# A change to a kernel

A Trainium2 kernel in raw Bass. Each change is traced through the code before it is run; then its result is given, and at the end why.

## The inputs

From the reference program:

~~~python
kernel_name = 'mk_decoder_preln_d1_seqx_r4_e86fe8'
~~~

The reference program's inputs, by name, type and shape:

~~~text
x: float32 [16, 256, 512]
fside_S2_0: float32 [256]
ctx_2048: float32 [16, 256, 512]
L0_attn_w_qkv: float32 [1536, 512]
L0_attn_w_proj: float32 [512, 512]
L0_xattn_k: float32 [32, 512]
L0_ffn_gate_w: float32 [512, 1536]
L0_ffn_up_w: float32 [512, 1536]
L0_ffn_down_w: float32 [1536, 512]
L0_ffn_gate_scale: float32 [1536]
L0_ffn_up_scale: float32 [1536]
L0_ffn_down_scale: float32 [512]
~~~

## The kernel

This version passes the check below. Parts that the changes do not touch are left out, as marked.

~~~python
from contextlib import ExitStack
import concourse.bass as bass
from concourse import mybir
F32 = mybir.dt.float32
F16 = mybir.dt.float16
BF16 = mybir.dt.bfloat16
I16 = mybir.dt.int16
I32 = mybir.dt.int32
ALU = mybir.AluOpType
ACT = mybir.ActivationFunctionType
AXIS = mybir.AxisListType
P = 128
# ... lines 13 to 22 left out
    def wait_ge(self, sem, value):
        if value > self.seen.get(sem, 0):
            self.eng.wait_ge(sem, value)
            self.seen[sem] = value
# ... lines 27 to 34 left out
class Banks:
    def __init__(self, tiles):
        self.tiles, self.n, self.freed, self.of = tiles, 0, [None] * len(tiles), {}
    def take(self, key, waits, released_by):
        i = self.n % len(self.tiles)
        self.n += 1
        if self.freed[i] is not None:
            waits.wait_ge(*self.freed[i])
        self.freed[i] = released_by
        self.of[key] = self.tiles[i]
        return self.tiles[i]
def decoder_kernel(nc, x, skip, ctx_in, w_qkv, w_proj, k_turned, w_gate, w_up, w_down,
                   gate_scale, up_scale, down_scale, x1_dram, wq8_dram, out):
    V, S, G, T, Y = nc.vector, nc.scalar, nc.gpsimd, nc.tensor, nc.sync
    B, N, C = x.shape
    HEADS, D = 16, C // 16
    CB = C // P
    NT = N // P
    M_HEADS, M_POS = k_turned.shape[0], N // k_turned.shape[0]
# ... lines 54 to 66 left out
    NX, NPACK, NP = 8, 3, 3
    HIGH_ON_ACT = (1, 2, 3, 4, 5, 6, 7)
    with ExitStack() as ctx:
# ... lines 70 to 73 left out
        def signal(name):
            return ctx.enter_context(nc.semaphore(name))
# ... lines 76 to 85 left out
        skips = sb(ctx, "skips", [P, M_HEADS, M_POS], F32)
        GROUP = 4
# ... lines 88 to 98 left out
        misc1 = Banks(misc_tiles + [pb(part1, "misc2", [P, 512], F32)])
# ... lines 100 to 137 left out
        GROUPS = M_HEADS // GROUP
        MT = B * M_POS
        L = C
        LB = L // P
# ... lines 142 to 144 left out
        misc2 = Banks(misc_tiles)
# ... lines 146 to 153 left out
        c_sb = q("c_sb", [P, L], F32)
        hankel = q("hankel", [P, L], F32)
        toep = [q(f"toep{i}", [P, L], F32) for i in range(2)]
        cT = [q(f"cT{i}", [P, LB, MT], F32) for i in range(2)]
        x_grp = [q(f"x_grp{i}", [P, GROUP, C], F32) for i in range(3)]
        v_sb = q("v_sb", [P, L], F32)
        planes = q("planes", [P, 2, L], I16)
        vT = q("vT", [P, LB, MT], F32)
# ... lines 162 to 171 left out
        oT = [q(f"oT{i}", [P, LB, MT], F32) for i in range(2)]
# ... lines 173 to 185 left out
        x1_head = x1_dram.rearrange("(b h i) c -> h b i c", h=M_HEADS, i=M_POS)
        out_head = out.rearrange("b (h i) c -> h b i c", h=M_HEADS)
        ctx_head = ctx_in.rearrange("b (h i) c -> h b i c", h=M_HEADS)
# ... lines 189 to 209 left out
        high_act, high_dve, low_done = signal("p_high_act"), signal("p_high_dve"), signal("p_low")
        pv_pe, pv_out = signal("pv_pe"), signal("pv_out")
        o_mult, omax_done, ostep_done, oscale_done = signal("o_mult"), signal("omax"), signal("ostep"), signal("oscale")
        o_sum, o_round, c2_done = signal("o_sum"), signal("o_round"), signal("c2")
        oqT_pe, oqT_done = signal("oqT_pe"), signal("oqT")
        proj_pe, x1_done = signal("proj_pe"), signal("x1")
        fw_in, fw_stored = signals("fw_in", 2), signal("fw_stored")
        fw_mask, fw_pow_done, fw_scaled, fw_added, fw_taken = (signal("fw_mask"), signal("fw_pow"), signal("fw_scaled"),
                                                               signal("fw_added"), signal("fw_taken"))
        m_xin, m_cin, m_tin = signals("m_xin", GROUP), signal("m_cin"), signal("m_tin")
# ... lines 220 to 226 stand in the diff
        m_own, m_sh, m_shc = signal("m_own"), signal("m_sh"), signal("m_shc")
        m_y, m_zm, m_z, m_o, m_x2 = signal("m_y"), signal("m_zm"), signal("m_z"), signal("m_o"), signal("m_x2")
        gate_up_in, down_in = signal("gate_up_in"), signal("down_in")
        d_in = signals("d_in", 2)
        d_pow_done, d_added, d_taken = signal("d_pow"), signal("d_added"), signal("d_taken")
        mx_done, mall_done, bound_done = signal("mx"), signal("mall"), signal("bound")
        f_var, f_rstd, f_shift, f_n, f_nh, f_nl = (signal("f_var"), signal("f_rstd"), signal("f_shift"),
                                                   signal("f_n"), signal("f_nh"), signal("f_nl"))
        f_turned = signal("f_turned")
        f_tr, f_T, f_gu, f_silu, f_fuse = signal("f_tr"), signal("f_T"), signal("f_gu"), signal("f_silu"), signal("f_fuse")
# ... lines 237 to 274 left out
        def high_done(n):
            b, p = divmod(n, PAIRS)
            if p in HIGH_ON_ACT:
                return high_act, b * len(HIGH_ON_ACT) + HIGH_ON_ACT.index(p) + 1
            other = [i for i in range(PAIRS) if i not in HIGH_ON_ACT]
            return high_dve, b * len(other) + other.index(p) + 1
# ... lines 281 to 310 left out
        HEAD_STEPS = 2 * LB
# ... lines 312 to 315 left out
        MIX_STEPS = M_HEADS * HEAD_STEPS
        ALL_STEPS = UNIT_AT + (GROUPS - 1) * GROUP_STEPS + UNIT_STEPS
        DOWN_ORDER = [(t, half) for j in range(0, GROUP, 2) for half in range(2) for t in (j, j + 1)]
        DOWN_END = [2 * IB + DOWN_ORDER.index((t, 1)) for t in range(GROUP)]
# ... lines 320 to 323 left out
                return (y_bank + gu_tiles + [shared_bank])[n % 6]
            return y_bank[n % 2]
        def n_shared(h, s):
            return SHARED_STEPS * (h - SHARED_FROM) + s + 1
        def row_of(h, s):
            return SHARED_ROWS[s // 2]
        SCALE_DOWN_AT = 20
        def groups(g, begin, steps):
            for gi in range(GROUPS):
                k = g - begin - gi * GROUP_STEPS
# ... lines 334 to 342 stand in the diff
            return 4 if h < GROUP else 3
        DOWN_AT, DOWN_PACE = 3, 3
        def turned(n):
            return 16 * 2 * GROUP * n
        def down_block(g, at):
            ib, k = divmod(g - DOWN_AT - at, DOWN_PACE)
            return ib if k == 0 and 0 <= ib < IB else None
        def on_gpsimd(h):
            return 1 <= h < GROUP
        def kv_counts(heads):
            more = sum(2 for h in range(heads) if on_gpsimd(h))
            return 2 * heads - more, 2 * heads + more
# ... lines 355 to 359 left out
        def tensor_program(tensor):
            w = Waits(tensor)
            def turn_weights(i):
                for ob in range(WB):
                    freed = (wT_act, 2 * i + ob // 2 + 1) if ob % 2 == 0 else (wT_dve, 2 * i + ob // 2 + 1)
                    w.wait_ge(const_done, C_BASE)
                    bank = misc1.take(("wT", i, ob), w, freed)[:].bitcast(BF16)
# ... lines 367 to 370 left out
            def weight_total(pieces, use):
                n = len(pieces)
                bank = misc1.take(("wtot", use), w, (wscale_done, use + 1))
# ... lines 374 to 376 left out
            def spread_c(b):
                bank = misc1.take(("cbc", b), w, (cbc_done, b + 1))
# ... lines 379 to 383 left out
            def turn_xq(b, j):
                w.wait_ge(xround_done, NT * (b + 1))
                bank = misc1.take(("xqT", b, j), w, (xqT_done, 2 * b + j + 1))
# ... lines 387 to 391 left out
            def multiply_qk(b, g2):
                qk, g0 = g2 // 2, (g2 % 2) * 2
                bank = misc1.take(("qk", b, g2), w, (qk_scaled, 4 * b + g2 + 1))
# ... lines 395 to 402 left out
            def multiply_v(b, t):
                bank = misc1.take(("v", b, t), w, (v_low, 2 * b + t + 1))
# ... lines 405 to 424 left out
            def turn_max(use):
                bank = misc1.take(("mT", use), w, (mT_low, use + 1))
# ... lines 427 to 468 left out
            def turn_oq(b, t):
                w.wait_ge(o_round, NT * b + t + 1)
                bank = misc1.take(("oqT", b, t), w, (oqT_done, 2 * b + t + 1))
# ... lines 472 to 474 left out
            def project_out(b, t):
                bank = misc1.take(("proj", b, t), w, (x1_done, out_count(b, t)))
# ... lines 477 to 482 left out
            def turn_c(h, banks):
                bank = banks.take(("cT", h), w, (m_cT, h + 1))
                w.wait_ge(m_cin, 16 * (h + 1))
                for lb in range(LB):
                    made = T.transpose(bank[:, lb * P:(lb + 1) * P], c_sb[:, lb * P:(lb + 1) * P], ident[:])
# ... lines 488 to 502 left out
            bank = misc1.take("tab", w, (tab_done, 1))
            w.wait_ge(rows_in, 32)
            T.transpose(bank[:, 0:2 * IB], rows_s[:], ident[0:2 * IB, 0:2 * IB]).then_inc(tab_pe, 1)
            for t in STEPS:
# ... lines 507 to 512 left out
                for b, k in batches(t, FINISH, 14):
                    if b < B - 2:
                        if k in OUT_TURN_AT:
                            turn_oq(b, OUT_TURN_AT.index(k))
                        if k in OUT_AT:
                            project_out(b, OUT_AT.index(k))
                    elif b == B - 2:
                        if k in NEXT_TURN_AT:
                            turn_oq(b, NEXT_TURN_AT.index(k))
# ... lines 522 to 529 left out
                for b, k in project_steps(t):
                    if k < 4:
                        multiply_qk(b, k)
                    elif k in V_AT:
                        multiply_v(b, V_AT.index(k))
# ... lines 535 to 545 left out
            misc2.freed[:] = misc1.freed[:2]
            w.wait_ge(*misc1.freed[2])
            w.wait_ge(max_done, B * PAIRS)
            def turn_v(h):
                bank = misc2.take(("vT", h), w, (m_vT, h + 1))
                w.wait_ge(m_v, h + 1)
                for lb in range(LB):
                    made = T.transpose(bank[:, lb * P:(lb + 1) * P], v_sb[:, lb * P:(lb + 1) * P], ident[:])
                made.then_inc(m_vtr, 1)
            def prepare(h, k):
                if k == 2 and 0 < h < C_TURNED_FROM:
                    turn_c(h, misc2)
                if k == 3 and h < V_TURNED_FROM:
# ... lines 559 to 572 left out
            def mix(h, s):
# ... lines 574 to 583 left out
                elif lb == 0:
                    made = T.matmul(to, tap(h, 0), keys_values(h, 0, half), start=True, stop=True)
                elif lb == 2:
                    w.wait_ge(m_own, 2 * (h - SHARED_FROM) + 1)
                    made = T.matmul(to, toep_own[:, 0, :], keys_values(h, 1, half), start=True, stop=True)
                elif lb == 1:
                    w.wait_ge(m_own, 2 * (h - SHARED_FROM) + 2)
                    made = T.matmul(to, toep_own[:, 2, :], keys_values(h, 2, half), start=True, stop=True)
                else:
                    T.matmul(to, toep_own[:, 1, :], keys_values(h, 0, half), start=True, stop=False)
# ... lines 594 to 600 stand in the diff
                made.then_inc(m_o, 1)
            def turn_fn(gi, cb):
                bank = misc2.take(("fT", gi, cb), w, (f_T, cb + 1))
                bb = bank[:].bitcast(F16).rearrange("p (s n) -> p s n", s=2)
                w.wait_ge(f_nh, GROUP * (gi + 1))
                w.wait_ge(f_nl, GROUP * (gi + 1))
                for part, src in ((0, fnh), (1, fnl)):
                    for t in range(GROUP):
                        made = T.transpose(bb[:, part, t * P:(t + 1) * P], src[:, t, cb * P:(cb + 1) * P], ident_h[:])
                made.then_inc(f_tr, 1)
            def gate_up(gi, ib, which):
# ... lines 612 to 617 left out
                bank = gu.take(("gu", gi, ib, which), w, freed)
# ... lines 619 to 623 left out
            def down(gi, t, second):
                w.wait_ge(d_taken, IB)
                n = IB * (gi + 1) if second else IB * gi + IB // 2 + 1
                if not second:
                    gu.take(("down", gi, t), w, (f_y, GROUP * gi + t + 1))
# ... lines 629 to 631 left out
                for ib in range(IB // 2 + 1, IB) if second else range(IB // 2 + 1):
                    for part, src in ((0, fuH[:, ib, :]), (1, fuL[ib])):
                        made = T.matmul(bank[:], src[:, t * P:(t + 1) * P], wd[:, ib, :],
                                        start=ib == 0 and part == 0, stop=ib == IB - 1 and part == 1)
                if second:
                    made.then_inc(f_down, 1)
            gu.freed[:] = [(m_zm, 2 * LB * GROUP)] * 3
            for k in range(PREPARE_STEPS):
                prepare(0, k)
            part1_done(w)
            for g in range(ALL_STEPS):
                h, s = divmod(g, HEAD_STEPS)
                if g < MIX_STEPS:
# ... lines 645 to 651 stand in the diff
                        turn_fn(gi, 2 * (k - 5))
                        turn_fn(gi, 2 * (k - 5) + 1)
                for gi, u in groups(g, UNIT_AT, UNITS):
                    if u < 2 * IB:
                        gate_up(gi, u // 2, u % 2)
                    else:
                        t, second = DOWN_ORDER[u - 2 * IB]
                        down(gi, t, second == 1)
                if h < M_HEADS - 1:
                    prepare(h + 1, s)
        def vector_program(vector):
            w = Waits(vector)
            chain = Chain(w, vec_step)
            def stats_in(b):
                xs, sm = x_sb[b % NX], small[b % 4]
# ... lines 667 to 670 left out
                for t in range(NT):
                    chain.wait()
                    chain.step(V.bn_stats(stats[:, t, :], xs[:, t, :]))
# ... lines 674 to 687 left out
            def magnitude(i):
                w.wait_ge(wraw_in[i], 16)
                V.tensor_reduce(out=wsums[:, i:i + 1], in_=wraw[i][:], op=ALU.add, axis=AXIS.XY,
                                apply_absolute_value=True).then_inc(wsum_done, 1)
            def weight_scale(n, at, use):
                w.wait_ge(wtot_pe, use + 1)
                bank = misc1.of["wtot", use]
                chain.step(V.tensor_reduce(out=ws[:, at:at + 1], in_=bank[:, 0:n], op=ALU.add, axis=AXIS.X))
# ... lines 696 to 699 left out
            def ternary(i):
# ... lines 701 to 706 left out
                dst, o_first = (wqkvT, i * C) if i < 3 else (wprojT, 0)
                for ob in range(1, WB, 2):
                    w.wait_ge(wtr_pe, WB * i + ob + 1)
                    src = misc1.of["wT", i, ob][:].bitcast(BF16)[:, 0:CB * P].rearrange("p (c o) -> p c o", c=CB)
                    V.tensor_copy(dst[:, :, o_first + ob * P:o_first + (ob + 1) * P], src).then_inc(wT_dve, 1)
# ... lines 712 to 758 left out
            def finish(b, k):
# ... lines 760 to 762 left out
                if k == 0:
# ... lines 764 to 766 left out
                    chain.step(V.tensor_tensor(raw[:, 0, :, 0:D], raw[:, 0, :, 0:D], raw[:, 0, :, VW:VW + D], ALU.add))
# ... lines 768 to 786 left out
            def add_out(b, t):
                xs, c2 = x_sb[b % NX], osmalls[b % 2][:, NT * 3:NT * 4]
                w.wait_ge(proj_pe, out_count(b, t))
                V.scalar_tensor_tensor(out=xs[:, t, :], in0=misc1.of["proj", b, t][:], scalar=c2[:, t:t + 1],
                                       in1=xs[:, t, :], op0=ALU.mult, op1=ALU.add).then_inc(x1_done, 1)
            def finish_last():
# ... lines 793 to 798 left out
                chain.step(V.tensor_tensor(raw[:, 0, :, 0:D], raw[:, 0, :, 0:D], raw[:, 0, :, VW:VW + D], ALU.add))
# ... lines 800 to 867 left out
            for t in STEPS:
# ... lines 869 to 880 left out
                for b, k in project_steps(t):
                    if 1 <= k < 5:
                        scale_qk(b, k - 1)
                    if k in V_SPLIT_AT:
                        split_v(b, V_SPLIT_AT.index(k))
# ... lines 886 to 902 left out
            def prepare(h, k):
                xs, sm = x_grp[h // GROUP % 3][:, h % GROUP, :], mstat[h % 2]
                mean, var, rstd, shift = (sm[:, 6 + j:7 + j] for j in range(4))
                if k == 0:
# ... lines 907 to 911 left out
                    chain.step(V.bn_stats(sm[:, 0:6], xs))
# ... lines 913 to 915 left out
                    V.tensor_scalar(rstd, var, EPS, None, ALU.add).then_inc(m_var, 1)
# ... lines 917 to 920 left out
                if k in (4, 5) and not on_gpsimd(h):
                    lb = k - 4
                    w.wait_ge(m_cT, h + 1)
                    w.wait_ge(m_vT, h + 1)
                    if h >= 2:
                        w.wait_ge(m_y, 2 * LB * (h - 1))
                    V.tensor_tensor(
                        kv[LB * (h % 2) + lb][:],
                        vT[:, lb, :].rearrange("p (b i) -> p b i", b=B).unsqueeze(2).broadcast_to([P, B, M_POS, M_POS]),
                        cT[h % 2][:, lb, :].rearrange("p (b j) -> p b j", b=B).unsqueeze(3).broadcast_to([P, B, M_POS, M_POS]),
                        ALU.mult).then_inc(m_kv, 1)
            def sum_skip(h):
# ... lines 933 to 935 left out
                V.tensor_reduce(out=g_skip[:], in_=kv_skip[:], op=ALU.add, axis=AXIS.X).then_inc(m_g, 1)
            def weigh_sum(n):
# ... lines 938 to 941 left out
                w.wait_ge(m_cT, h + 1)
                bank = row_bank(n)
                y = bank[:].rearrange("p (b j i) -> p b j i", b=HB, i=M_POS)
                weight = cT[h % 2][:, lb, own].rearrange("p (b i) -> p b i", b=HB).unsqueeze(2).broadcast_to([P, HB, M_POS, M_POS])
                if h >= SHARED_FROM and lb > 0:
                    for step, part in enumerate({1: (1, 2), 2: (0, 1), 3: (0, 2)}[lb]):
                        w.wait_ge(m_shc, n_shared(h, 2 * part + half))
                        op = ALU.subtract if lb == 1 and step == 0 else ALU.add
                        chain.step(V.tensor_tensor(bank[:], shared[2 * part + half][:], bank[:], op))
                        chain.wait()
                w.wait_ge(m_z, n)
# ... lines 953 to 964 stand in the diff
                w.wait_ge(f_silu, n + 1)
                w.wait_ge(f_gu, 2 * n + 2)
                w.wait_ge(bound_done, 1)
                if n >= 2:
                    w.wait_ge(f_fl, n - 1)
                V.scalar_tensor_tensor(out=fu[n % 2][:], in0=gu.of["gu", gi, ib, 1][:], scalar=us[:, ib:ib + 1],
                                       in1=sil[n % 2][:], op0=ALU.mult, op1=ALU.mult).then_inc(f_fuse, 1)
            def norm(gi, k):
                xg, sm = x_grp[gi % 3], fstat[gi % 2]
                mv = sm[:, 6:6 + 2 * GROUP]
                rstd, shift = sm[:, 6 + 2 * GROUP:6 + 3 * GROUP], sm[:, 6 + 3 * GROUP:6 + 4 * GROUP]
                if k in (0, 1):
# ... lines 977 to 983 stand in the diff
                        chain.step(V.bn_aggr(mv[:, 2 * t:2 * t + 2], sm[:, 0:6]))
                    if k == 1:
                        chain.wait()
                        V.tensor_scalar(rstd, mv[:, 1::2], EPS, None, ALU.add).then_inc(f_var, 1)
                elif k == 2:
                    w.wait_ge(f_rstd, gi + 1)
                    V.scalar_tensor_tensor(out=shift, in0=mv[:, 0::2], scalar=-1.0, in1=rstd, op0=ALU.mult,
                                           op1=ALU.mult).then_inc(f_shift, 1)
            def unit(gi, u):
                if 2 <= u <= 2 * IB and u % 2 == 0:
                    fuse(gi, u // 2 - 1)
                if u - 1 in DOWN_END:
                    t = DOWN_END.index(u - 1)
# ... lines 997 to 1030 left out
            for k in range(PREPARE_STEPS):
                prepare(0, k)
                if k == 0:
                    w.wait_ge(c2_done, B + 1)
                    add_out(B - 1, 1)
                if k == 1:
                    fuse_bound()
            part1_done(w)
            for g in range(ALL_STEPS):
                h, s = divmod(g, HEAD_STEPS)
                if 0 < g <= MIX_STEPS:
# ... lines 1042 to 1048 stand in the diff
                for gi, k in groups(g, GROUP_NORM_AT, NORM_STEPS):
                    norm(gi, k)
                if h < M_HEADS - 1:
                    prepare(h + 1, s)
                if (ib := down_block(g, 0)) is not None:
                    down_weights(ib)
                if g == SCALE_DOWN_AT:
                    scale_down()
        def scalar_program(scalar):
            w = Waits(scalar)
            def moments(b):
                sm = small[b % 4]
                w.wait_ge(stats_done, b + 1)
                S.activation(sm[:, 4:6], sm[:, 1:2 * NT:2], ACT.Copy, bias=EPS)
                S.activation(sm[:, 14:16], sm[:, 0:2 * NT:2], ACT.Copy, scale=-1.0).then_inc(var_done, 1)
            def step_in(b):
                sm = small[b % 4]
                w.wait_ge(xmax_done, b + 1)
                S.activation(sm[:, 12:14], sm[:, 8:10], ACT.Copy, scale=1.0 / 127.0).then_inc(c_done, 1)
            def normalise(b):
                xs, sm = x_sb[b % NX], small[b % 4]
# ... lines 1070 to 1072 left out
                for t in range(NT):
                    made = S.activation(xn[:, t, 0:C], xs[:, t, :], ACT.Identity, bias=sm[:, 6 + t:7 + t], scale=sm[:, 4 + t:5 + t])
                made.then_inc(xn_done, 1)
            def round_in(b, t):
# ... lines 1077 to 1080 left out
                S.activation(xn[:, t, 0:C], xn[:, t, 0:C], ACT.Copy, bias=ROUND, scale=sm[:, 10 + t:11 + t]).then_inc(xround_done, 1)
            def diagonal(b):
# ... lines 1083 to 1087 left out
                for t in range(NT):
                    made = S.activation(diag[:, t, :], ident[:], ACT.Copy, scale=sm[:, 12 + t:13 + t])
                made.then_inc(diag_done, 1)
            def copy_c(b):
# ... lines 1092 to 1094 left out
                S.activation(cbc[b % 2][:], misc1.of["cbc", b][:, 0:N], ACT.Copy).then_inc(cbc_done, 1)
            def copy_xqT(b, j):
# ... lines 1097 to 1099 left out
                src = misc1.of["xqT", b, j][:].rearrange("p (c n) -> p c n", c=2)
                S.activation(xqT[b % 3][:, 2 * j:2 * j + 2, :], src, ACT.Copy, bias=-ROUND).then_inc(xqT_done, 1)
            def round_weights(i):
# ... lines 1103 to 1105 left out
                S.activation(wraw[i][:], wraw[i][:], ACT.Copy, bias=ROUND, scale=ws[:, 2 * use + 1:2 * use + 2]).then_inc(wround_done, 1)
            def copy_weights(i):
                dst, o_first = (wqkvT, i * C) if i < 3 else (wprojT, 0)
                for ob in range(0, WB, 2):
                    w.wait_ge(wtr_pe, WB * i + ob + 1)
                    src = misc1.of["wT", i, ob][:].bitcast(BF16)[:, 0:CB * P].rearrange("p (c o) -> p c o", c=CB)
                    S.activation(dst[:, :, o_first + ob * P:o_first + (ob + 1) * P], src, ACT.Copy).then_inc(wT_act, 1)
            def high_qk(b, g2):
# ... lines 1114 to 1117 left out
                S.activation(qkhl[b % 2][:, qk, 0, g0:g0 + 2, :], qkt[n % 3][:], ACT.Copy).then_inc(qk_high, 1)
            def high_max(use):
# ... lines 1120 to 1123 left out
                S.activation(nmT[use % 2][0:32, :], misc1.of["mT", use][0:32, 0:N], ACT.Copy).then_inc(mT_high, 1)
# ... lines 1125 to 1130 left out
            def high_part(n):
# ... lines 1132 to 1134 left out
                S.activation(pH[n % NP][:], pT[n % NP][:], ACT.Copy).then_inc(high_act, 1)
            def weighed(n):
# ... lines 1137 to 1141 left out
                S.activation(oraw[b % 2][:, :, 2 * p:2 * p + 2, :], acc, ACT.Copy).then_inc(pv_out, 1)
            def finish(b, k):
                osmall = osmalls[b % 2]
                am, step, inv, c2 = (osmall[:, NT * j:NT * (j + 1)] for j in range(4))
                if k == 3:
# ... lines 1147 to 1149 left out
                    S.activation(step, am, ACT.Copy, scale=1.0 / 127.0).then_inc(ostep_done, 1)
                for t in range(NT):
                    if k == OUT_ROUND_AT[t]:
                        w.wait_ge(oscale_done, b + 1)
                        S.activation(o_sb[:, t, 0:C], o_sb[:, t, 0:C], ACT.Copy, bias=ROUND, scale=inv[:, t:t + 1]).then_inc(o_round, 1)
                if k == OUT_ROUND_AT[1]:
# ... lines 1156 to 1158 left out
                    S.activation(c2, step, ACT.Copy, scale=ws[:, 5:6]).then_inc(c2_done, 1)
                copy_at = NEXT_COPY_AT if b == B - 2 else OUT_COPY_AT
                if k in copy_at:
                    copy_oqT(b, copy_at.index(k))
            def copy_oqT(b, t):
# ... lines 1164 to 1166 left out
                src = misc1.of["oqT", b, t][:].rearrange("p (c n) -> p c n", c=CB)
                S.activation(oqT[:, :, t * P:(t + 1) * P], src, ACT.Copy, bias=-ROUND).then_inc(oqT_done, 1)
            def finish_last():
# ... lines 1170 to 1174 left out
                for t in range(NT):
                    w.wait_ge(omax_done, b + t + 1)
                    S.activation(step[:, t:t + 1], am[:, t:t + 1], ACT.Copy, scale=1.0 / 127.0).then_inc(ostep_done, 1)
                    w.wait_ge(oscale_done, b + t + 1)
                    S.activation(o_sb[:, t, 0:C], o_sb[:, t, 0:C], ACT.Copy, bias=ROUND, scale=inv[:, t:t + 1]).then_inc(o_round, 1)
# ... lines 1180 to 1184 left out
                    S.activation(c2[:, t:t + 1], step[:, t:t + 1], ACT.Copy, scale=ws[:, 5:6]).then_inc(c2_done, 1)
                copy_oqT(b, 1)
            def scale_piece(n):
                w.wait_ge(fw_pow_done, n + 1)
                S.activation(fw_pow[n % 2][:], fw_pow[n % 2][:], ACT.Copy, scale=FP8_STEP).then_inc(fw_scaled, 1)
            def turn_taps(h):
# ... lines 1191 to 1193 left out
                S.activation(toep[h % 2][:], hankel[:, ::-1], ACT.Copy).then_inc(m_toep, 1)
            def copy_cT(h, banks):
# ... lines 1196 to 1199 left out
                S.activation(cT[h % 2][:].rearrange("p a b -> p (a b)"), banks.of["cT", h][:], ACT.Copy).then_inc(m_cT, 1)
# ... lines 1201 to 1270 left out
                    turn_taps(0)
                    copy_cT(0, misc1)
            scored(w)
            def prepare(h, k):
                if k == 0 and h > 0:
                    turn_taps(h)
                if k == (2 if h < V_TURNED_FROM else 1):
                    xs, sm = x_grp[h // GROUP % 3][:, h % GROUP, :], mstat[h % 2]
                    w.wait_ge(m_shift, h + 1)
                    if h < V_TURNED_FROM:
# ... lines 1281 to 1286 stand in the diff
                        split_v(h)
                    if h >= C_TURNED_FROM:
                        join_c(h)
                    elif h > 0:
                        copy_cT(h, misc2)
                if k == 3 and h >= V_TURNED_FROM:
                    join_v(h)
                elif k == 3:
                    w.wait_ge(m_vtr, h + 1)
                    if h > 0:
# ... lines 1297 to 1324 stand in the diff
                    w.wait_ge(m_zm, 2 * LB * (h - 1) + (4 if s // 2 == 1 else 6) + s % 2 + 1)
                S.activation(shared[s][:], shared_bank[:], ACT.Copy).then_inc(m_shc, 1)
            def silu(gi, ib):
                n = IB * gi + ib
                w.wait_ge(f_gu, 2 * n + 1)
                w.wait_ge(tab_done, 1)
                if n >= 2:
                    w.wait_ge(f_fuse, n - 1)
                S.activation(sil[n % 2][:], gu.of["gu", gi, ib, 0][:], ACT.Silu, scale=gs[:, ib:ib + 1]).then_inc(f_silu, 1)
            def high_fu(gi, ib):
# ... lines 1335 to 1338 left out
                S.activation(fuH[:, ib, :], fu[n % 2][:], ACT.Copy).then_inc(f_fh, 1)
            def norm(gi, k):
                sm = fstat[gi % 2]
                rstd, shift = sm[:, 6 + 2 * GROUP:6 + 3 * GROUP], sm[:, 6 + 3 * GROUP:6 + 4 * GROUP]
                if k in (2, 3):
                    for t in (2 * (k - 2), 2 * (k - 2) + 1):
# ... lines 1345 to 1348 left out
                        S.activation(fn[n % 2][:], x_grp[gi % 3][:, t, :], ACT.Identity, bias=shift[:, t:t + 1],
# ... lines 1350 to 1353 left out
                        S.activation(fnh[:, t, :], fn[n % 2][:], ACT.Copy).then_inc(f_nh, 1)
                elif k in (5, 6) and gi == GROUPS - 1:
                    for cb in (2 * (k - 5), 2 * (k - 5) + 1):
# ... lines 1357 to 1359 left out
                        src = misc2.of["fT", gi, cb][:].bitcast(F16).rearrange("p (s n) -> p s n", s=2)
                        S.activation(fT[:, cb, :, :], src, ACT.Copy).then_inc(f_T, 1)
# ... lines 1362 to 1369 left out
            for k in range(PREPARE_STEPS):
                prepare(0, k)
            part1_done(w)
            for g in range(ALL_STEPS):
                h, s = divmod(g, HEAD_STEPS)
                if SHARED_FROM <= h < M_HEADS and s < SHARED_STEPS:
                    copy_shared(h, s)
                for gi, u in groups(g, UNIT_AT, UNITS):
                    unit(gi, u)
                for gi, k in groups(g, GROUP_NORM_AT, NORM_STEPS):
# ... lines 1380 to 1385 stand in the diff
            w = Waits(gpsimd)
            chain = Chain(w, pool_step)
            G.memset(ident[:], 0.0).then_inc(const_done, 1)
            w.wait_ge(const_done, 1)
            G.affine_select(out=ident[:], in_=ident[:], compare_op=ALU.not_equal, fill=1.0, base=0,
                            pattern=[[-1, P]], channel_multiplier=1).then_inc(const_done, 1)
            G.memset(ones[:], 1.0).then_inc(const_done, 1)
            G.memset(minus_half[:], -0.5).then_inc(const_done, 1)
            G.memset(xn[:, :, C], EPS).then_inc(const_done, 1)
            w.wait_ge(const_done, C_IDENT)
# ... lines 1396 to 1432 left out
            def sum_parts(b):
                raw = oraw[b % 2]
                w.wait_ge(pv_out, PAIRS * (b + 1))
                G.tensor_tensor(raw[:, 1, :, 0:D], raw[:, 1, :, 0:D], raw[:, 1, :, VW:VW + D], ALU.add).then_inc(o_sum, 1)
            def add_piece(n):
                w.wait_ge(fw_scaled, n + 1)
                G.tensor_tensor(fw_raw[n % 2][:], fw_raw[n % 2][:], fw_pow[n % 2][:], ALU.add).then_inc(fw_added, 1)
# ... lines 1440 to 1473 left out
            def prepare(h, k):
# ... lines 1475 to 1480 left out
                if k == 6 and h >= SHARED_FROM:
# ... lines 1482 to 1484 left out
                    G.tensor_tensor(kv_sum[:], block(h, 0), block(h, 1), ALU.add).then_inc(m_kvs, 1)
# ... lines 1486 to 1489 left out
            def make_kv(h, lb):
                w.wait_ge(m_cT, h + 1)
                w.wait_ge(m_vT, h + 1)
                if h >= 2:
                    w.wait_ge(m_y, 2 * LB * (h - 1))
                G.tensor_tensor(
                    block(h, lb),
                    vT[:, lb, :].rearrange("p (b i) -> p b i", b=B).unsqueeze(2).broadcast_to([P, B, M_POS, M_POS]),
                    cT[h % 2][:, lb, :].rearrange("p (b j) -> p b j", b=B).unsqueeze(3).broadcast_to([P, B, M_POS, M_POS]),
                    ALU.mult).then_inc(m_kvp, 1)
            def make_own(h):
# ... lines 1501 to 1503 left out
                chain.step(G.tensor_tensor(toep_own[:, 0:2, :], taps[:, 0:2, :], taps[:, 2:3, :].broadcast_to([P, 2, P]), ALU.add))
                chain.wait()
                G.tensor_tensor(toep_own[:, 0:2, :], taps[:, 1::2, :], toep_own[:, 0:2, :], ALU.subtract).then_inc(m_own, 1)
            def within(h, s):
                if s == 0 and h >= SHARED_FROM:
# ... lines 1509 to 1513 left out
                    G.tensor_tensor(kv12[:], block(h, 1), block(h, 2), ALU.add).then_inc(m_kvs, 1)
                if s == 1:
                    make_kv(h, 3)
                if s == 2 and h >= SHARED_FROM:
                    w.wait_ge(m_sh, n_shared(h, 1))
                    G.tensor_tensor(kv_sum[:], block(h, 0), block(h, 2), ALU.add).then_inc(m_kvs, 1)
                if s == 3:
                    if h >= SHARED_FROM:
                        taps = toep[h % 2][:].rearrange("p (d c) -> p d c", d=LB)
                        G.tensor_tensor(toep_own[:, 2, :], taps[:, 0, :], taps[:, 1, :], ALU.add).then_inc(m_own, 1)
# ... lines 1524 to 1527 left out
                    if h > 0:
                        w.wait_ge(m_g, h)
                    G.tensor_tensor(kv_skip[:], diagonal, skips[:, h:h + 1, :].broadcast_to([P, LB * B, M_POS]),
                                    ALU.mult).then_inc(m_kvk, 1)
            def spread_skip(h):
                w.wait_ge(m_g, h + 1)
                if h > 0:
                    w.wait_ge(m_oc, h)
                G.tensor_tensor(c_skip[:].rearrange("p l (b j) -> p (l b) j", b=B), cT[h % 2][:].rearrange("p l (b j) -> p (l b) j", b=B),
                                g_skip[:].unsqueeze(2).broadcast_to([P, LB * B, M_POS]), ALU.mult).then_inc(m_ck, 1)
            def add_skip(h):
# ... lines 1539 to 1544 stand in the diff
                if ib >= IB - 4:
                    w.wait_ge(d_taken, IB)
                G.tensor_tensor(fuL[ib][:], fu[n % 2][:], fuH[:, ib, :], ALU.subtract).then_inc(f_fl, 1)
            def norm(gi, k):
                if k == 1:
                    rstd = fstat[gi % 2][:, 6 + 2 * GROUP:6 + 3 * GROUP]
                    w.wait_ge(f_var, gi + 1)
                    G.tensor_tensor(rstd, rstd, minus_half[:, 0:GROUP], ALU.pow).then_inc(f_rstd, 1)
                elif k in (3, 4):
                    for t in (2 * (k - 3), 2 * (k - 3) + 1):
                        n = GROUP * gi + t
# ... lines 1556 to 1559 left out
            def unit(gi, u):
# ... lines 1561 to 1564 left out
                if u - 2 in DOWN_END:
                    t = DOWN_END.index(u - 2)
                    n = GROUP * gi + t
                    w.wait_ge(f_y, n + 1)
                    G.tensor_tensor(yo[n % 2][:], yo[n % 2][:], x_grp[gi % 3][:, t, :], ALU.add).then_inc(f_out, 1)
            def down_weights(ib):
                raw, pw = d_raw[ib % 2], d_pow[ib % 2]
                w.wait_ge(d_pow_done, ib + 1)
                G.tensor_tensor(raw[:], raw[:], pw[:], ALU.add).then_inc(d_added, 1)
# ... lines 1574 to 1578 left out
            for g in range(ALL_STEPS):
                h, s = divmod(g, HEAD_STEPS)
                if h < M_HEADS:
                    within(h, s)
                if g == MIX_STEPS or (s == 1 and 1 <= h < M_HEADS):
                    add_skip(h - 1)
                if s == 7 and h < M_HEADS:
                    spread_skip(h)
                for gi, u in groups(g, UNIT_AT, UNIT_STEPS):
                    unit(gi, u)
                for gi, k in groups(g, GROUP_NORM_AT, NORM_STEPS):
# ... lines 1590 to 1595 stand in the diff
            w = Waits(sync)
            def load_x(b):
                if b >= NX:
                    w.wait_ge(x1_out[b % NX], 16 * (b // NX))
                Y.dma_start(x_sb[b % NX][:], x[b].rearrange("(t p) c -> p t c", p=P)).then_inc(x_in[b % 4], 16)
            def pack_qk(b):
                pack = packs[b % NPACK]
                hl = qkhl[b % 2][:].rearrange("p q l g n -> p (q l) g n")
                w.wait_ge(qk_high, 4 * (b + 1))
                w.wait_ge(qk_low, 4 * (b + 1))
                if b >= NPACK:
                    w.wait_ge(st_pe, PAIRS * (b - NPACK + 1))
                for r in range(R):
                    for j in range(4):
                        q_part, k_part = j // 2, j % 2
                        Y.dma_start(pack[j * D:(j + 1) * D, :, r, :, :],
                                    hl[r * D:(r + 1) * D, q_part:3 + k_part:2 + k_part - q_part, :, :]).then_inc(packed[b % NPACK], 16)
            def store_half(b, t):
                w.wait_ge(x1_done, out_count(b, t))
                Y.dma_start(x1_dram[b * N + t * P:b * N + (t + 1) * P, :], x_sb[b % NX][:, t, :]).then_inc(x1_last[t], 16)
            def store_x1(b):
                w.wait_ge(x1_done, 2 * (b + 1))
                Y.dma_start(x1_dram[b * N:(b + 1) * N, :].rearrange("(t p) c -> p t c", p=P),
                            x_sb[b % NX][:]).then_inc(x1_out[b % NX], 16)
            def load_piece(n):
# ... lines 1621 to 1627 left out
                Y.dma_start(fw_raw[n % 2][:], (w_gate, w_up)[m][cb * P:(cb + 1) * P, o * PIECE:(o + 1) * PIECE]).then_inc(fw_in[n % 2], 16)
            def store_piece(n):
                m, at = divmod(n, PIECES // 2)
                w.wait_ge(fw_taken, n + 1)
                Y.dma_start(wq8[m, at], fw_out[:]).then_inc(fw_stored, 16)
            def load_ctx(h):
                if h <= C_TURNED_FROM:
                    w.wait_ge(m_ctr, h)
                else:
                    w.wait_ge(m_cT, h)
                Y.dma_start(c_sb[:], ctx_head[h]).then_inc(m_cin, 16)
            def load_taps(h):
                w.wait_ge(m_toep, h)
                turned = bass.AP(tensor=k_turned.tensor, offset=h * k_turned.shape[1], ap=[[1, P], [1, L]])
                Y.dma_start(hankel[:], turned).then_inc(m_tin, 16)
            load_x(0)
            qkv_view = w_qkv.rearrange("(g t p) c -> g p t c", p=P, t=WB)
            for i in range(3):
                Y.dma_start(wraw[i][:], qkv_view[i]).then_inc(wraw_in[i], 16)
            load_x(1)
            Y.dma_start(wraw[3][:], w_proj.rearrange("(g t p) c -> g p t c", p=P, t=WB)[0]).then_inc(wraw_in[3], 16)
# ... lines 1649 to 1673 left out
            def load_first(h):
                x1_stored_but_two(w)
                Y.dma_start(x_grp[0][0:(B - 2) * M_POS, h, :], x1_head[h, 0:B - 2]).then_inc(m_xin[h], 16)
            def load_rows(b, h):
                w.wait_ge(x1_done, out_count(b, 0))
                Y.dma_start(x_grp[0][b * M_POS:(b + 1) * M_POS, h, :],
                            x_sb[b % NX][h * M_POS:(h + 1) * M_POS, 0, :]).then_inc(m_xrows[h], 16)
            def load_x1(h):
# ... lines 1682 to 1685 left out
                Y.dma_start(x_grp[gi % 3][:, h % GROUP, :], x1_head[h]).then_inc(m_xin[h % GROUP], 16)
# ... lines 1687 to 1690 left out
            def gate_up_load(k):
                m, cb = divmod(k, CB)
                n = INNER // PIECE
                Y.dma_start((wg, wu)[m][:, cb, :].rearrange("p (n c) -> p n c", c=PIECE),
                            wq8[m, cb * n:(cb + 1) * n].rearrange("n p c -> p n c")).then_inc(gate_up_in, 16)
            def down_load(ib):
                if ib >= 2:
                    w.wait_ge(d_taken, ib - 1)
                Y.dma_start(d_raw[ib % 2][:], w_down[ib * P:(ib + 1) * P, :]).then_inc(d_in[ib % 2], 16)
            def turn_fn(gi, t):
                w.wait_ge(f_nl, GROUP * gi + t + 1)
                if gi > 0:
                    w.wait_ge(f_gu, 2 * IB * gi)
# ... lines 1704 to 1716 stand in the diff
                Y.dma_start(out_head[n], yo[n % 2][:]).then_inc(f_stored[n % 2], 16)
            for h in range(2):
                load_first(h)
            for b in (B - 2, B - 1):
                for h in range(2):
                    load_rows(b, h)
            for t in range(NT):
                for b in (B - 2, B - 1):
                    store_half(b, t)
            load_taps(1)
            load_ctx(1)
            part1_done(w)
            Y.dma_start(down_bc[:], down_scale.rearrange("(o c) -> o c", o=1).broadcast_to([P, C])).then_inc(down_in, 16)
            for g in range(ALL_STEPS):
                h, s = divmod(g, HEAD_STEPS)
                if s == 4 and h + 2 < M_HEADS:
                    prepare(h + 2)
                if s == 7 and C_TURNED_FROM <= h + 2 < M_HEADS:
# ... lines 1735 to 1740 stand in the diff
                    down_load(0)
                    down_load(1)
                if (ib := down_block(g, 1)) is not None and ib + 2 < IB:
                    down_load(ib + 2)
                for gi, k in groups(g, GROUP_NORM_AT, NORM_STEPS):
                    if k in (3, 4) and gi < GROUPS - 1:
                        turn_fn(gi, 2 * (k - 3))
                        turn_fn(gi, 2 * (k - 3) + 1)
                for gi, u in groups(g, UNIT_AT, UNIT_STEPS):
                    if u - 3 in DOWN_END:
                        store_out(gi, DOWN_END.index(u - 3))
            for i in range(2):
                w.wait_ge(f_stored[i], 16 * (M_HEADS // 2))
# ... lines 1754 to 1781 left out
~~~

## The check

Each version is built for the chip and then run in the instruction-level simulator with its race detector on. The run must end, and the outputs must be finite and agree with the reference within bounds. A version can fail by a data race, a semaphore race, a deadlock, NaN or inf, wrong values, a read of memory that it has not written, or a refusal by the build. The simulator fills memory that was never written with NaN and refuses most reads of bytes that still belong to an earlier tile.

## Change 1, to the kernel above

~~~diff
--- before.py
+++ after.py
@@ -220,7 +220,7 @@
         m_xrows = signals("m_xrows", 2)
         m_toep, m_var, m_rstd, m_shift, m_v = (signal("m_toep"), signal("m_var"), signal("m_rstd"),
                                                signal("m_shift"), signal("m_v"))
-        m_csplit, m_cturned, m_vsplit, m_vturned = signal("m_csplit"), signal("m_cturned"), signal("m_vsplit"), signal("m_vturned")
+        m_split, m_turned, m_ojoin, m_xsum = signal("m_split"), signal("m_turned"), signal("m_ojoin"), signal("m_xsum")
         m_ctr, m_cT, m_vtr, m_vT = signal("m_ctr"), signal("m_cT"), signal("m_vtr"), signal("m_vT")
         m_kvk, m_g, m_ck, m_oc, skips_in = signal("m_kvk"), signal("m_g"), signal("m_ck"), signal("m_oc"), signal("skips_in")
         m_kv, m_kvp, m_kvs = signal("m_kv"), signal("m_kvp"), signal("m_kvs")
@@ -334,9 +334,20 @@
                 if 0 <= k < steps:
                     yield gi, k
         C_TURNED_FROM, V_TURNED_FROM = 2, 5
-        def planes_read(w, heads):
-            if heads > V_TURNED_FROM:
-                w.wait_ge(m_vturned, 16 * (heads - V_TURNED_FROM))
+        O_TURNED_FROM = GROUP
+        def by_transfer(h):
+            return O_TURNED_FROM <= h < M_HEADS and h % GROUP != GROUP - 1
+        def n_transfer(heads):
+            return sum(by_transfer(h) for h in range(heads))
+        def outputs_read(h):
+            return (m_ojoin, n_transfer(h + 1)) if by_transfer(h) else (m_o, h + 1 - n_transfer(h + 1))
+        def outputs_added(h):
+            return (m_xsum, n_transfer(h + 1)) if by_transfer(h) else (m_x2, h + 1 - n_transfer(h + 1))
+        PLANES = [use for h in range(M_HEADS) for use, there in
+                  ((("v", h + 1), V_TURNED_FROM <= h + 1 < M_HEADS), (("o", h - 1), by_transfer(h - 1)),
+                   (("c", h + 2), C_TURNED_FROM <= h + 2 < M_HEADS)) if there]
+        def n_planes(what, h):
+            return PLANES.index((what, h)) + 1
         def words(tile):
             return tile.bitcast(I16).rearrange("p (n s) -> p n s", s=2)
         def back_at(h):
@@ -594,7 +605,7 @@
                     made = T.matmul(to, tap(h, 0), keys_values(h, 3, half), start=False, stop=True)
                 made.then_inc(m_y, 1)
             def turn_back(h):
-                bank = misc2.take(("o", h), w, (m_x2, h + 1))
+                bank = misc2.take(("o", h), w, outputs_added(h))
                 w.wait_ge(m_oc, h + 1)
                 for lb in range(LB):
                     made = T.transpose(bank[:, lb * P:(lb + 1) * P], oT[h % 2][:, lb, :], ident[:])
@@ -645,7 +656,7 @@
                     mix(h, s)
                     if h >= SHARED_FROM and s < SHARED_STEPS:
                         mix_shared(h, s)
-                if g == MIX_STEPS or (1 <= h < M_HEADS and s == back_at(h)):
+                if g == MIX_STEPS or (1 <= h < M_HEADS and s == back_at(h) and not by_transfer(h - 1)):
                     turn_back(h - 1)
                 for gi, k in groups(g, GROUP_NORM_AT, NORM_STEPS):
                     if k in (5, 6) and gi == GROUPS - 1:
@@ -953,12 +964,12 @@
                 V.tensor_tensor(z[:], y, weight, ALU.mult).then_inc(m_zm, 1)
                 w.wait_ge(m_zm, n + 1)
                 if h >= 2:
-                    w.wait_ge(m_o, h - 1)
+                    w.wait_ge(*outputs_read(h - 2))
                 V.tensor_reduce(out=oT[h % 2][:, lb, own].rearrange("p (b j) -> p b j", b=HB),
                                 in_=z[:], op=ALU.add, axis=AXIS.X).then_inc(m_z, 1)
             def add_mixed(h):
                 xs = x_grp[h // GROUP % 3][:, h % GROUP, :]
-                w.wait_ge(m_o, h + 1)
+                w.wait_ge(m_o, h + 1 - n_transfer(h + 1))
                 V.tensor_tensor(xs, misc2.of["o", h][:], xs, ALU.add).then_inc(m_x2, 1)
             def fuse(gi, ib):
                 n = IB * gi + ib
@@ -977,7 +988,7 @@
                     if gi >= 2:
                         w.wait_ge(f_n, GROUP * (gi - 1))
                     for t in (2 * k, 2 * k + 1):
-                        w.wait_ge(m_x2, GROUP * gi + t + 1)
+                        w.wait_ge(*outputs_added(GROUP * gi + t))
                         chain.wait()
                         chain.step(V.bn_stats(sm[:, 0:6], xg[:, t, :]))
                         chain.wait()
@@ -1042,7 +1053,7 @@
                     weigh_sum(g - 1)
                 if s == 6 and h < M_HEADS:
                     sum_skip(h)
-                if g == MIX_STEPS or (1 <= h < M_HEADS and s == back_at(h) + (h % GROUP > 0)):
+                if g == MIX_STEPS or (1 <= h < M_HEADS and s == back_at(h) + (h % GROUP > 0) and not by_transfer(h - 1)):
                     add_mixed(h - 1)
                 for gi, u in groups(g, UNIT_AT, UNIT_STEPS):
                     unit(gi, u)
@@ -1281,6 +1292,8 @@
                         w.wait_ge(m_vtr, h)
                     else:
                         w.wait_ge(m_vT, h)
+                    if n_transfer(h - 1) > 0:
+                        w.wait_ge(m_xsum, n_transfer(h - 1))
                     S.activation(v_sb[:], xs, ACT.Identity, bias=sm[:, 9:10], scale=sm[:, 8:9]).then_inc(m_v, 1)
                 if k == 2:
                     if h >= V_TURNED_FROM:
@@ -1297,28 +1310,34 @@
                         w.wait_ge(m_kv, kv_counts(h)[0])
                         w.wait_ge(m_kvp, kv_counts(h)[1])
                     S.activation(vT[:].rearrange("p a b -> p (a b)"), misc2.of["vT", h][:], ACT.Copy).then_inc(m_vT, 1)
+            def split(what, h, src):
+                w.wait_ge(m_turned, 16 * (n_planes(what, h) - 1))
+                S.activation(planes[:], words(src).rearrange("p n s -> p s n"), ACT.Copy).then_inc(m_split, 1)
+            def join(dst, turned_to):
+                return S.activation(words(dst), turned_to.bitcast(I16).rearrange("p (s n) -> p n s", s=2), ACT.Copy)
             def split_c(h):
                 w.wait_ge(m_cin, 16 * (h + 1))
-                if h > C_TURNED_FROM:
-                    w.wait_ge(m_cturned, 16 * (h - C_TURNED_FROM))
-                planes_read(w, h)
-                S.activation(planes[:], words(c_sb[:]).rearrange("p n s -> p s n"), ACT.Copy).then_inc(m_csplit, 1)
+                split("c", h, c_sb[:])
             def split_v(h):
                 w.wait_ge(m_v, h + 1)
-                w.wait_ge(m_cturned, 16 * (h - C_TURNED_FROM + 1))
-                S.activation(planes[:], words(v_sb[:]).rearrange("p n s -> p s n"), ACT.Copy).then_inc(m_vsplit, 1)
+                split("v", h, v_sb[:])
+            def split_o(h):
+                w.wait_ge(m_oc, h + 1)
+                split("o", h, oT[h % 2][:].rearrange("p a b -> p (a b)"))
             def join_v(h):
-                w.wait_ge(m_vturned, 16 * (h - V_TURNED_FROM + 1))
+                w.wait_ge(m_turned, 16 * n_planes("v", h))
                 w.wait_ge(m_kv, kv_counts(h)[0])
                 w.wait_ge(m_kvp, kv_counts(h)[1])
-                S.activation(words(vT[:].rearrange("p a b -> p (a b)")),
-                             v_sb[:].bitcast(I16).rearrange("p (s n) -> p n s", s=2), ACT.Copy).then_inc(m_vT, 1)
+                join(vT[:].rearrange("p a b -> p (a b)"), v_sb[:]).then_inc(m_vT, 1)
             def join_c(h):
-                w.wait_ge(m_cturned, 16 * (h - C_TURNED_FROM + 1))
+                w.wait_ge(m_turned, 16 * n_planes("c", h))
                 w.wait_ge(m_z, 2 * LB * (h - 1))
                 w.wait_ge(m_ck, h - 1)
-                S.activation(words(cT[h % 2][:].rearrange("p a b -> p (a b)")),
-                             c_sb[:].bitcast(I16).rearrange("p (s n) -> p n s", s=2), ACT.Copy).then_inc(m_cT, 1)
+                join(cT[h % 2][:].rearrange("p a b -> p (a b)"), c_sb[:]).then_inc(m_cT, 1)
+            def join_o(h):
+                w.wait_ge(m_turned, 16 * n_planes("o", h))
+                w.wait_ge(m_vT, min(h + 3, M_HEADS))
+                join(v_sb[:], oT[h % 2][:].rearrange("p a b -> p (a b)")).then_inc(m_ojoin, 1)
             def copy_shared(h, s):
                 w.wait_ge(m_sh, n_shared(h, s))
                 if h > SHARED_FROM:
@@ -1380,6 +1399,10 @@
                     norm(gi, k)
                 if h < M_HEADS - 1:
                     prepare(h + 1, s)
+                if s == 3 and by_transfer(h - 1):
+                    split_o(h - 1)
+                if s == 5 and by_transfer(h - 1):
+                    join_o(h - 1)
                 if s == 6 and C_TURNED_FROM <= h + 2 < M_HEADS:
                     split_c(h + 2)
         def gpsimd_program(gpsimd):
@@ -1539,6 +1562,10 @@
                 w.wait_ge(m_ck, h + 1)
                 w.wait_ge(m_z, 2 * LB * (h + 1))
                 G.tensor_tensor(oT[h % 2][:], oT[h % 2][:], c_skip[:], ALU.add).then_inc(m_oc, 1)
+            def add_turned(h):
+                xs = x_grp[h // GROUP % 3][:, h % GROUP, :]
+                w.wait_ge(m_ojoin, n_transfer(h + 1))
+                G.tensor_tensor(xs, xs, v_sb[:], ALU.add).then_inc(m_xsum, 1)
             def low_fu(gi, ib):
                 n = IB * gi + ib
                 w.wait_ge(f_fh, n + 1)
@@ -1590,6 +1617,8 @@
                     norm(gi, k)
                 if h < M_HEADS - 1:
                     prepare(h + 1, s)
+                if s == 6 and by_transfer(h - 1):
+                    add_turned(h - 1)
                 if (ib := down_block(g, 1)) is not None:
                     down_weights(ib)
         def sync_program(sync):
@@ -1704,13 +1733,17 @@
                 for part, src in ((0, fnh), (1, fnl)):
                     Y.dma_start(fT[:, :, part, t * P:(t + 1) * P], src[:, t, :], transpose=True).then_inc(f_turned, 16)
             def turn_v(h):
-                w.wait_ge(m_vsplit, h - V_TURNED_FROM + 1)
+                w.wait_ge(m_split, n_planes("v", h))
                 Y.dma_start(v_sb[:].bitcast(I16).rearrange("p (g n) -> p g n", n=P),
-                            planes[:].rearrange("p s n -> p (s n)"), transpose=True).then_inc(m_vturned, 16)
+                            planes[:].rearrange("p s n -> p (s n)"), transpose=True).then_inc(m_turned, 16)
             def turn_c(h):
-                w.wait_ge(m_csplit, h - C_TURNED_FROM + 1)
+                w.wait_ge(m_split, n_planes("c", h))
                 Y.dma_start(c_sb[:].bitcast(I16).rearrange("p (g n) -> p g n", n=P),
-                            planes[:].rearrange("p s n -> p (s n)"), transpose=True).then_inc(m_cturned, 16)
+                            planes[:].rearrange("p s n -> p (s n)"), transpose=True).then_inc(m_turned, 16)
+            def turn_o(h):
+                w.wait_ge(m_split, n_planes("o", h))
+                Y.dma_start(oT[h % 2][:].rearrange("p a b -> p (a b)").bitcast(I16).rearrange("p (g n) -> p g n", n=P),
+                            planes[:].rearrange("p s n -> p (s n)"), transpose=True).then_inc(m_turned, 16)
             def store_out(gi, t):
                 n = GROUP * gi + t
                 w.wait_ge(f_out, n + 1)
@@ -1735,6 +1768,8 @@
                     turn_c(h + 2)
                 if s == 2 and V_TURNED_FROM <= h + 1 < M_HEADS:
                     turn_v(h + 1)
+                if s == 3 and by_transfer(h - 1):
+                    turn_o(h - 1)
                 if g < 2 * CB:
                     gate_up_load(g)
                 if g == max(DOWN_AT - 3, 0):
~~~

### Trace

1. The diff, hunk by hunk.
 - Signals: `m_csplit, m_cturned, m_vsplit, m_vturned` become `m_split, m_turned, m_ojoin, m_xsum`.
 - Helpers: `planes_read` goes; `by_transfer`, `n_transfer`, `outputs_read`, `outputs_added`, `PLANES`, `n_planes` come.
 - Tensor: `turn_back` takes its `misc2` bank with `outputs_added(h)`, and the call is skipped when `by_transfer(h - 1)`.
 - Vector: `weigh_sum` waits on `outputs_read(h - 2)`; `add_mixed` waits on a reduced `m_o`; `norm` waits on `outputs_added`; the `add_mixed` call is skipped for transfer heads.
 - Scalar: a new `m_xsum` wait stands before the `v_sb` write; `split`, `join`, `split_o` and `join_o` appear, called at s 3 and s 5.
 - GpSimd: `add_turned` reads `v_sb` and adds into `x_grp`, called at s 6.
 - Sync: `turn_v` and `turn_c` use the shared counters; `turn_o` transposes `planes` into `oT[h % 2]` at s 3.

2. Which heads go by transfer? `O_TURNED_FROM <= h < M_HEADS and h % GROUP != GROUP - 1` with GROUP 4 gives 4, 5, 6, 8, 9, 10 and so on. `n_transfer(heads)` sums over `range(heads)`, so it counts heads 0 to heads-1: n_transfer(4)=0, n_transfer(5)=1, n_transfer(6)=2, n_transfer(7)=3, n_transfer(8)=3. HEAD_STEPS is 2 * LB; C is 512, since a 512-column `[P, 512]` bank holds LB blocks of P columns, so LB is 4 and a head has 8 steps.

3. Does the PLANES order equal the order of ACT's splits? The list begins h=0: c2 (1); h=1: c3 (2); h=2: c4 (3); h=3: c5 (4); h=4: v5 (5), c6 (6); h=5: v6 (7), o4 (8), c7 (9). ACT in iteration h runs `split_v(h + 1)` through `prepare(h+1, 2)`, then `split_o(h - 1)` at s 3, then `split_c(h + 2)` at s 6. The orders agree. At the end, iteration M_HEADS-1 has o(M_HEADS-2) only; the last head has remainder 3 and is not a transfer. The order holds.

4. Can two transfers in flight share `m_turned`? The Trainium skill, in DMA: Bandwidth & Descriptors, warns that two DMAs in flight on one semaphore can fill each other's count. `split` waits `m_turned` for 16 * (n - 1) before it raises `m_split` to n, and each turn waits `m_split` for n. For o4, n is 8: the split waits 112, so seven transfers have landed before the eighth is issued. Only one is in flight. The same wait protects the single `planes` tile from being overwritten while a transpose reads it.

5. Do the non-transfer counters add up? `m_o` and `m_x2` advance only for heads 0 to 3, 7, 11 and so on. For head 3: 4 - 0 = 4. For head 7: 8 - n_transfer(8) = 5, the fifth `turn_back`. `outputs_added(7)` is `(m_x2, 5)`, and the fifth `add_mixed` raises it. `outputs_read(4)` is `(m_ojoin, 1)`, which guards `oT[0]` before head 6 writes it. These values are met in order.

6. The operands of the new path: `join_o` copies 16-bit halves of `oT` into `v_sb` on ACT, in SBUF; `turn_o` is a transpose of 2-byte elements from Sync into SBUF, like `turn_v`; `add_turned` reads and writes SBUF only, so GpSimd meets no PSUM. Nothing illegal shows here.

7. Who uses `v_sb` in iteration h? ACT writes it at s 1 for head h+1, `split_v(h + 1)` reads it at s 2, `turn_v(h + 1)` overwrites it, `join_v(h + 1)` reads it at s 3, `join_o(h - 1)` writes it at s 5, GpSimd reads it at s 6. `join_o` waits `m_vT` for `min(h + 3, M_HEADS)`; for head 4 that is 7, which is `join_v(6)` in iteration 5 at s 3, earlier on ACT. That wait can be met.

8. Can the new wait before the s 1 write be met? The lines are `if n_transfer(h - 1) > 0:` and `w.wait_ge(m_xsum, n_transfer(h - 1))`, where h is the argument of scalar `prepare`. The caller passes h + 1.
 - Iteration 4, s 1: `prepare(5, 1)`, n_transfer(4)=0, no wait.
 - Iteration 5, s 1: `prepare(6, 1)`. 6 >= V_TURNED_FROM, so the branch is taken at k 1. n_transfer(5)=1, so ACT waits for `m_xsum` >= 1.
 `m_xsum` is raised only by `add_turned`. The first call is `add_turned(4)`, in GpSimd iteration 5 at s 6, after `w.wait_ge(m_ojoin, n_transfer(h + 1))`, which is `m_ojoin` >= 1. `m_ojoin` is raised only by `join_o`, and the first is `join_o(4)` under `if s == 5 and by_transfer(h - 1)`, iteration 5, s 5, on ACT. That is four steps after the wait at s 1 on the same in-order stream.

9. Could the wait be skipped? `Waits.wait_ge` emits unless `value > self.seen.get(sem, 0)` fails; `m_xsum` is new, so seen is 0 and 1 > 0 emits it. Could head 4's join come earlier? It needs h - 1 = 4, so h = 5, at s 5 only. Is M_HEADS large enough? M_POS squared times half the batches fills a 512-column bank while B * M_POS is P, which gives M_POS 8 and B 16, and N / M_POS = 32 heads for N 256; prepare(6) occurs. So ACT waits at (5, 1) for GpSimd, which waits at (5, 6) for ACT's (5, 5). The cycle is closed.

10. Does something fail before it? Up to iteration 5, s 1, the changed code only renumbers the c and v transfers, traced in steps 3 and 4, and heads 0 to 3 keep their old counts. No fault was found there. The rest of the chip then stalls: Vector lacks `m_v` progress and Sync lacks `m_split` 7.

11. Forecast: the fault is a wait cycle on ACT and GpSimd, certain on every schedule, at the first transfer head. The run should stop with ACT waiting on `m_xsum`.

Verdict before the run: it deadlocks (chance of passing: 3 in 100).

### Result

The version deadlocked.

~~~text
DeadlockException: Deadlock detected!
simulate(): machine quiescent with 29 timeline(s) still parked — deadlock:
  core 0 I-11845: parked on SemWait { wait: SyncWait { sync_type: semaphore, id: 220, ant_name: Some("m_shc"), wait_mode: sem_ge_imm, wait_value: Some(3), wait_reg: None }, receive_overhead_ns: 7 }
  core 0 I-16634: parked on SemWait { wait: SyncWait { sync_type: semaphore, id: 205, ant_name: Some("m_xsum"), wait_mode: sem_ge_imm, wait_value: Some(1), wait_reg: None }, receive_overhead_ns: 8 }
  core 0 I-19027: parked on SemWait { wait: SyncWait { sync_type: semaphore, id: 248, ant_name: Some("f_fh"), wait_mode: sem_ge_imm, wait_value: Some(1), wait_reg: None }, receive_overhead_ns: 35 }
  core 0 I-20637: parked on SemWait { wait: SyncWait { sync_type: semaphore, id: 202, ant_name: Some("m_split"), wait_mode: sem_ge_imm, wait_value: Some(7), wait_reg: None }, receive_overhead_ns: 0 }
  core 0 I-6260: parked on SemWait { wait: SyncWait { sync_type: semaphore, id: 220, ant_name: Some("m_shc"), wait_mode: sem_ge_imm, wait_value: Some(3), wait_reg: None }, receive_overhead_ns: 29 }
[cut]
~~~

## Trying a fix

Step 8 found it: I-16634, parked on `m_xsum` for 1, is the wait for head 4 before that head's join. The write must wait only for joins already issued, `n_transfer(h - 2)`. The last `join_o`, with no such write before it, needs its own wait.

~~~diff
--- before.py
+++ after.py
@@ -1293,6 +1293,6 @@
                     else:
                         w.wait_ge(m_vT, h)
-                    if n_transfer(h - 1) > 0:
-                        w.wait_ge(m_xsum, n_transfer(h - 1))
+                    if n_transfer(h - 2) > 0:
+                        w.wait_ge(m_xsum, n_transfer(h - 2))
                     S.activation(v_sb[:], xs, ACT.Identity, bias=sm[:, 9:10], scale=sm[:, 8:9]).then_inc(m_v, 1)
                 if k == 2:
@@ -1338,4 +1338,5 @@
                 w.wait_ge(m_turned, 16 * n_planes("o", h))
                 w.wait_ge(m_vT, min(h + 3, M_HEADS))
+                w.wait_ge(m_xsum, n_transfer(h))
                 join(v_sb[:], oT[h % 2][:].rearrange("p a b -> p (a b)")).then_inc(m_ojoin, 1)
             def copy_shared(h, s):
~~~

In iteration 5 the write for head 6 now needs 0; in iteration 6 the write for head 7 needs 1, raised by `add_turned(4)` in iteration 5. The wait in `join_o` asks for heads below h, so `join_o(30)` follows the read by `add_turned(29)`; elsewhere it adds nothing new. No tile or increment is added. What remains is a fault in the new data path, hidden until now, or a clash with left-out lines. Chance of passing: 84 in 100.

The patched version passed the check.

The run confirms that the cycle is gone with `n_transfer(h - 2)`; the patched version was not run on a chip. This cures the fault and gives up no part of the change. The added wait in `join_o` was not tested alone, and "needs its own wait" is too strong: `split_o(30)` waits for `m_oc`, which `add_skip(30)` raises after `add_turned(29)` on GpSimd. The hunk repeats an order already there.

## Why change 1 failed

The rule comes from the code: one engine's stream cannot pass its own wait, so a guard may count only events that need nothing issued later on that stream. Before the change no printed GpSimd addition read `v_sb`, and the waits on `m_vtr` or `m_vT` sufficed for its next write. The Trainium skill (Debugging Trainium Hangs) lists unsatisfiable waits as a cause of hangs, so a chip would hang too; not run.

The trace in hindsight. The forecast before the first run was right. Step 8 decided it, by placing the wait and the join that must feed it on the same engine. One aside in step 10 is not supported: it says that Vector lacks `m_v` progress, but no printed Vector line waits on `m_v`. The wait that the shown message and `weigh_sum` point to for Vector is likely `m_shc`. The result bears out the PLANES count of step 3, since `m_split` is parked at 7, the number of v6. Step 9 inferred the head count from tile shapes rather than from a printed value; the parked wait shows that head 6 is reached. Step 9 also has GpSimd waiting at (5, 6), which the shown message does not bear out: the only printed line that waits on `f_fh` is in GpSimd's `low_fu`, so GpSimd likely stopped earlier, at I-19027, for a count that ACT's `high_fu` raises. The cause stands, because `add_turned(4)` would still need `join_o(4)`, later on ACT than the wait. Step 10, that nothing fails earlier, is also borne out, and the pass of the patched version agrees with steps 4, 5 and 7.

To carry over. When an engine's stream gains a wait, work out which iteration issues it, allowing for a shifted argument such as h + 1, and check that the awaited count needs nothing issued later on the waiting engine, whether directly or through other engines.
